# Moving the low-half subtraction to GpSimd, interleaving the gathers with it, and placing two layer outputs in PSUM

A Trainium2 kernel in raw Bass, reviewed for correctness before it was run.

## The reference

~~~python
import numpy as np
import jax
import jax.numpy as jnp
def _softmax(x, axis=-1):
    return jax.nn.softmax(x, axis=axis)
def _gelu(x):
    return jax.nn.gelu(x, approximate=True)
def _silu(x):
    return jax.nn.silu(x)
def _sigmoid(x):
    return jax.nn.sigmoid(x)
def _layernorm(x, axis=-1, eps=1e-05):
    m = jnp.mean(x, axis=axis, keepdims=True)
    v = jnp.var(x, axis=axis, keepdims=True)
    return (x - m) / jnp.sqrt(v + eps)
def _scatter_add(tgt, idx, src, axis=0):
    return tgt.at[idx].add(src)
def _segment_sum(src, seg, n):
    return jax.ops.segment_sum(src, seg, n)
kernel_name = 'mk_dlrm_tower_d1_rec_r8_524a89'
def setup_inputs(seed: int=0):
    np.random.seed(seed)
    _w = jnp.asarray
    def _rec_inputs():
        import jax
        import jax.numpy as jnp
        _tk = jax.random.key(seed)
        dense_ctx = jax.random.normal(jax.random.fold_in(_tk, 190), (512, 16), jnp.float32)
        ids = jnp.stack([jax.random.randint(jax.random.fold_in(_tk, 200 + f), (512,), 0, v, jnp.int32) for f, v in enumerate([1250, 1250, 125000, 1250, 1250, 125000, 125000, 12500, 125000, 1000, 1000, 125000, 1000, 1250, 1000, 12500, 1250, 125000, 1000, 12500, 12500, 12500, 1000, 12500, 12500, 1000, 12500, 1000, 125000, 1000, 1000, 1250, 1000, 1250, 12500, 1250, 1250, 1000, 12500])], axis=1)
        tbl_0 = 0.05 * jax.random.normal(jax.random.fold_in(_tk, 500 + 0), (1250, 16), jnp.float32)
        tbl_1 = 0.05 * jax.random.normal(jax.random.fold_in(_tk, 500 + 1), (1250, 16), jnp.float32)
        tbl_2 = 0.05 * jax.random.normal(jax.random.fold_in(_tk, 500 + 2), (125000, 16), jnp.float32)
        tbl_3 = 0.05 * jax.random.normal(jax.random.fold_in(_tk, 500 + 3), (1250, 16), jnp.float32)
        tbl_4 = 0.05 * jax.random.normal(jax.random.fold_in(_tk, 500 + 4), (1250, 16), jnp.float32)
        tbl_5 = 0.05 * jax.random.normal(jax.random.fold_in(_tk, 500 + 5), (125000, 16), jnp.float32)
        tbl_6 = 0.05 * jax.random.normal(jax.random.fold_in(_tk, 500 + 6), (125000, 16), jnp.float32)
        tbl_7 = 0.05 * jax.random.normal(jax.random.fold_in(_tk, 500 + 7), (12500, 16), jnp.float32)
        tbl_8 = 0.05 * jax.random.normal(jax.random.fold_in(_tk, 500 + 8), (125000, 16), jnp.float32)
        tbl_9 = 0.05 * jax.random.normal(jax.random.fold_in(_tk, 500 + 9), (1000, 16), jnp.float32)
        tbl_10 = 0.05 * jax.random.normal(jax.random.fold_in(_tk, 500 + 10), (1000, 16), jnp.float32)
        tbl_11 = 0.05 * jax.random.normal(jax.random.fold_in(_tk, 500 + 11), (125000, 16), jnp.float32)
        tbl_12 = 0.05 * jax.random.normal(jax.random.fold_in(_tk, 500 + 12), (1000, 16), jnp.float32)
        tbl_13 = 0.05 * jax.random.normal(jax.random.fold_in(_tk, 500 + 13), (1250, 16), jnp.float32)
        tbl_14 = 0.05 * jax.random.normal(jax.random.fold_in(_tk, 500 + 14), (1000, 16), jnp.float32)
        tbl_15 = 0.05 * jax.random.normal(jax.random.fold_in(_tk, 500 + 15), (12500, 16), jnp.float32)
        tbl_16 = 0.05 * jax.random.normal(jax.random.fold_in(_tk, 500 + 16), (1250, 16), jnp.float32)
        tbl_17 = 0.05 * jax.random.normal(jax.random.fold_in(_tk, 500 + 17), (125000, 16), jnp.float32)
        tbl_18 = 0.05 * jax.random.normal(jax.random.fold_in(_tk, 500 + 18), (1000, 16), jnp.float32)
        tbl_19 = 0.05 * jax.random.normal(jax.random.fold_in(_tk, 500 + 19), (12500, 16), jnp.float32)
        tbl_20 = 0.05 * jax.random.normal(jax.random.fold_in(_tk, 500 + 20), (12500, 16), jnp.float32)
        tbl_21 = 0.05 * jax.random.normal(jax.random.fold_in(_tk, 500 + 21), (12500, 16), jnp.float32)
        tbl_22 = 0.05 * jax.random.normal(jax.random.fold_in(_tk, 500 + 22), (1000, 16), jnp.float32)
        tbl_23 = 0.05 * jax.random.normal(jax.random.fold_in(_tk, 500 + 23), (12500, 16), jnp.float32)
        tbl_24 = 0.05 * jax.random.normal(jax.random.fold_in(_tk, 500 + 24), (12500, 16), jnp.float32)
        tbl_25 = 0.05 * jax.random.normal(jax.random.fold_in(_tk, 500 + 25), (1000, 16), jnp.float32)
        tbl_26 = 0.05 * jax.random.normal(jax.random.fold_in(_tk, 500 + 26), (12500, 16), jnp.float32)
        tbl_27 = 0.05 * jax.random.normal(jax.random.fold_in(_tk, 500 + 27), (1000, 16), jnp.float32)
        tbl_28 = 0.05 * jax.random.normal(jax.random.fold_in(_tk, 500 + 28), (125000, 16), jnp.float32)
        tbl_29 = 0.05 * jax.random.normal(jax.random.fold_in(_tk, 500 + 29), (1000, 16), jnp.float32)
        tbl_30 = 0.05 * jax.random.normal(jax.random.fold_in(_tk, 500 + 30), (1000, 16), jnp.float32)
        tbl_31 = 0.05 * jax.random.normal(jax.random.fold_in(_tk, 500 + 31), (1250, 16), jnp.float32)
        tbl_32 = 0.05 * jax.random.normal(jax.random.fold_in(_tk, 500 + 32), (1000, 16), jnp.float32)
        tbl_33 = 0.05 * jax.random.normal(jax.random.fold_in(_tk, 500 + 33), (1250, 16), jnp.float32)
        tbl_34 = 0.05 * jax.random.normal(jax.random.fold_in(_tk, 500 + 34), (12500, 16), jnp.float32)
        tbl_35 = 0.05 * jax.random.normal(jax.random.fold_in(_tk, 500 + 35), (1250, 16), jnp.float32)
        tbl_36 = 0.05 * jax.random.normal(jax.random.fold_in(_tk, 500 + 36), (1250, 16), jnp.float32)
        tbl_37 = 0.05 * jax.random.normal(jax.random.fold_in(_tk, 500 + 37), (1000, 16), jnp.float32)
        tbl_38 = 0.05 * jax.random.normal(jax.random.fold_in(_tk, 500 + 38), (12500, 16), jnp.float32)
        _rk = jax.random.fold_in(_tk, 7)
        W_top1 = 0.05 * jax.random.normal(jax.random.fold_in(_tk, 801), (400, 512), jnp.float32)
        W_top2 = 0.0441942 * jax.random.normal(jax.random.fold_in(_tk, 802), (512, 256), jnp.float32)
        W_top3 = 0.0625 * jax.random.normal(jax.random.fold_in(_tk, 803), (256, 1), jnp.float32)
        b_top1 = jnp.zeros((512,), jnp.float32)
        b_top2 = jnp.zeros((256,), jnp.float32)
        return (dense_ctx, ids, tbl_0, tbl_1, tbl_2, tbl_3, tbl_4, tbl_5, tbl_6, tbl_7, tbl_8, tbl_9, tbl_10, tbl_11, tbl_12, tbl_13, tbl_14, tbl_15, tbl_16, tbl_17, tbl_18, tbl_19, tbl_20, tbl_21, tbl_22, tbl_23, tbl_24, tbl_25, tbl_26, tbl_27, tbl_28, tbl_29, tbl_30, tbl_31, tbl_32, tbl_33, tbl_34, tbl_35, tbl_36, tbl_37, tbl_38, W_top1, b_top1, W_top2, b_top2, W_top3)
    dense_ctx, ids, tbl_0, tbl_1, tbl_2, tbl_3, tbl_4, tbl_5, tbl_6, tbl_7, tbl_8, tbl_9, tbl_10, tbl_11, tbl_12, tbl_13, tbl_14, tbl_15, tbl_16, tbl_17, tbl_18, tbl_19, tbl_20, tbl_21, tbl_22, tbl_23, tbl_24, tbl_25, tbl_26, tbl_27, tbl_28, tbl_29, tbl_30, tbl_31, tbl_32, tbl_33, tbl_34, tbl_35, tbl_36, tbl_37, tbl_38, W_top1, b_top1, W_top2, b_top2, W_top3 = _rec_inputs()
    def _L0_rec_setup():
        import jax, jax.numpy as jnp
        import numpy as np
        M_FIELDS = 39
        EMB_D = 16
        UNITS = [128, 128, 128]
        BATCH = 256
        def _cin_forward(x, ws, bs):
            b, m, D = x.shape
            prev = x
            logit = []
            for k in range(len(ws)):
                h = prev.shape[1]
                z = jnp.einsum('bmd,bhd->bdmh', x, prev).reshape(b, D, m * h)
                t = jnp.einsum('bdc,co->bdo', z, ws[k]) + bs[k]
                t = jnp.transpose(t, (0, 2, 1))
                norm = jnp.sqrt(jnp.sum(t * t, axis=(-2, -1), keepdims=True))
                t = t / norm
                logit.append(t)
                prev = t
            return jnp.sum(jnp.concatenate(logit, axis=1), axis=-1)
        key = jax.random.key(seed)
        ks = jax.random.split(key, 4)
        x = jax.random.normal(ks[0], (BATCH, M_FIELDS, EMB_D), dtype=jnp.float32)
        w0 = jax.random.normal(ks[1], (M_FIELDS * M_FIELDS, UNITS[0]), dtype=jnp.float32) * 0.05
        w1 = jax.random.normal(ks[2], (UNITS[0] * M_FIELDS, UNITS[1]), dtype=jnp.float32) * 0.05
        w2 = jax.random.normal(ks[3], (UNITS[1] * M_FIELDS, UNITS[2]), dtype=jnp.float32) * 0.05
        b0 = jnp.zeros((UNITS[0],), dtype=jnp.float32)
        b1 = jnp.zeros((UNITS[1],), dtype=jnp.float32)
        b2 = jnp.zeros((UNITS[2],), dtype=jnp.float32)
        return {'x': x, 'w0': w0, 'w1': w1, 'w2': w2, 'b0': b0, 'b1': b1, 'b2': b2}
    _L0_rec_all = _L0_rec_setup()
    _L0_rec_in = {k: v for k, v in _L0_rec_all.items() if k in ('w0', 'w1', 'w2', 'b0', 'b1', 'b2')}
    del _L0_rec_all
    return {'dense_ctx': dense_ctx, 'ids': ids, 'tbl_0': tbl_0, 'tbl_1': tbl_1, 'tbl_2': tbl_2, 'tbl_3': tbl_3, 'tbl_4': tbl_4, 'tbl_5': tbl_5, 'tbl_6': tbl_6, 'tbl_7': tbl_7, 'tbl_8': tbl_8, 'tbl_9': tbl_9, 'tbl_10': tbl_10, 'tbl_11': tbl_11, 'tbl_12': tbl_12, 'tbl_13': tbl_13, 'tbl_14': tbl_14, 'tbl_15': tbl_15, 'tbl_16': tbl_16, 'tbl_17': tbl_17, 'tbl_18': tbl_18, 'tbl_19': tbl_19, 'tbl_20': tbl_20, 'tbl_21': tbl_21, 'tbl_22': tbl_22, 'tbl_23': tbl_23, 'tbl_24': tbl_24, 'tbl_25': tbl_25, 'tbl_26': tbl_26, 'tbl_27': tbl_27, 'tbl_28': tbl_28, 'tbl_29': tbl_29, 'tbl_30': tbl_30, 'tbl_31': tbl_31, 'tbl_32': tbl_32, 'tbl_33': tbl_33, 'tbl_34': tbl_34, 'tbl_35': tbl_35, 'tbl_36': tbl_36, 'tbl_37': tbl_37, 'tbl_38': tbl_38, 'W_top1': W_top1, 'b_top1': b_top1, 'W_top2': W_top2, 'b_top2': b_top2, 'W_top3': W_top3, 'L0_rec_w0': _L0_rec_in['w0'], 'L0_rec_w1': _L0_rec_in['w1'], 'L0_rec_w2': _L0_rec_in['w2'], 'L0_rec_b0': _L0_rec_in['b0'], 'L0_rec_b1': _L0_rec_in['b1'], 'L0_rec_b2': _L0_rec_in['b2']}
def reference(dense_ctx, ids, tbl_0, tbl_1, tbl_2, tbl_3, tbl_4, tbl_5, tbl_6, tbl_7, tbl_8, tbl_9, tbl_10, tbl_11, tbl_12, tbl_13, tbl_14, tbl_15, tbl_16, tbl_17, tbl_18, tbl_19, tbl_20, tbl_21, tbl_22, tbl_23, tbl_24, tbl_25, tbl_26, tbl_27, tbl_28, tbl_29, tbl_30, tbl_31, tbl_32, tbl_33, tbl_34, tbl_35, tbl_36, tbl_37, tbl_38, W_top1, b_top1, W_top2, b_top2, W_top3, L0_rec_w0, L0_rec_w1, L0_rec_w2, L0_rec_b0, L0_rec_b1, L0_rec_b2):
    import jax
    import jax.numpy as jnp
    def _L0_rec_ref(x, w0, w1, w2, b0, b1, b2):
        import jax, jax.numpy as jnp
        import numpy as np
        M_FIELDS = 39
        EMB_D = 16
        UNITS = [128, 128, 128]
        BATCH = 256
        def _cin_forward(x, ws, bs):
            b, m, D = x.shape
            prev = x
            logit = []
            for k in range(len(ws)):
                h = prev.shape[1]
                z = jnp.einsum('bmd,bhd->bdmh', x, prev).reshape(b, D, m * h)
                t = jnp.einsum('bdc,co->bdo', z, ws[k]) + bs[k]
                t = jnp.transpose(t, (0, 2, 1))
                norm = jnp.sqrt(jnp.sum(t * t, axis=(-2, -1), keepdims=True))
                t = t / norm
                logit.append(t)
                prev = t
            return jnp.sum(jnp.concatenate(logit, axis=1), axis=-1)
        return _cin_forward(x, [w0, w1, w2], [b0, b1, b2])
    e = jnp.stack([tbl_0[ids[:, 0]], tbl_1[ids[:, 1]], tbl_2[ids[:, 2]], tbl_3[ids[:, 3]], tbl_4[ids[:, 4]], tbl_5[ids[:, 5]], tbl_6[ids[:, 6]], tbl_7[ids[:, 7]], tbl_8[ids[:, 8]], tbl_9[ids[:, 9]], tbl_10[ids[:, 10]], tbl_11[ids[:, 11]], tbl_12[ids[:, 12]], tbl_13[ids[:, 13]], tbl_14[ids[:, 14]], tbl_15[ids[:, 15]], tbl_16[ids[:, 16]], tbl_17[ids[:, 17]], tbl_18[ids[:, 18]], tbl_19[ids[:, 19]], tbl_20[ids[:, 20]], tbl_21[ids[:, 21]], tbl_22[ids[:, 22]], tbl_23[ids[:, 23]], tbl_24[ids[:, 24]], tbl_25[ids[:, 25]], tbl_26[ids[:, 26]], tbl_27[ids[:, 27]], tbl_28[ids[:, 28]], tbl_29[ids[:, 29]], tbl_30[ids[:, 30]], tbl_31[ids[:, 31]], tbl_32[ids[:, 32]], tbl_33[ids[:, 33]], tbl_34[ids[:, 34]], tbl_35[ids[:, 35]], tbl_36[ids[:, 36]], tbl_37[ids[:, 37]], tbl_38[ids[:, 38]]], axis=1)
    z = _L0_rec_ref(e, L0_rec_w0, L0_rec_w1, L0_rec_w2, L0_rec_b0, L0_rec_b1, L0_rec_b2)
    z = z.reshape(z.shape[0], -1)
    h = jnp.concatenate([z, dense_ctx], axis=1)
    h = jnp.maximum(h @ W_top1 + b_top1, 0.0)
    h = jnp.maximum(h @ W_top2 + b_top2, 0.0)
    y = h @ W_top3
    return y
_drawn_inputs = setup_inputs
def setup_inputs(seed=0):
    import zlib
    import numpy as np
    out = dict(_drawn_inputs(seed))
    spreads = {'b_top1': (0.0, 0.1),
     'b_top2': (0.0, 0.1),
     'L0_rec_b0': (0.0, 0.1),
     'L0_rec_b1': (0.0, 0.1),
     'L0_rec_b2': (0.0, 0.1)}
    factors = {'tbl_0': 8.0,
     'tbl_1': 8.0,
     'tbl_2': 8.0,
     'tbl_3': 8.0,
     'tbl_4': 8.0,
     'tbl_5': 8.0,
     'tbl_6': 8.0,
     'tbl_7': 8.0,
     'tbl_8': 8.0,
     'tbl_9': 8.0,
     'tbl_10': 8.0,
     'tbl_11': 8.0,
     'tbl_12': 8.0,
     'tbl_13': 8.0,
     'tbl_14': 8.0,
     'tbl_15': 8.0,
     'tbl_16': 8.0,
     'tbl_17': 8.0,
     'tbl_18': 8.0,
     'tbl_19': 8.0,
     'tbl_20': 8.0,
     'tbl_21': 8.0,
     'tbl_22': 8.0,
     'tbl_23': 8.0,
     'tbl_24': 8.0,
     'tbl_25': 8.0,
     'tbl_26': 8.0,
     'tbl_27': 8.0,
     'tbl_28': 8.0,
     'tbl_29': 8.0,
     'tbl_30': 8.0,
     'tbl_31': 8.0,
     'tbl_32': 8.0,
     'tbl_33': 8.0,
     'tbl_34': 8.0,
     'tbl_35': 8.0,
     'tbl_36': 8.0,
     'tbl_37': 8.0,
     'tbl_38': 8.0,
     'L0_rec_w0': 5.954,
     'L0_rec_w1': 8.0,
     'L0_rec_w2': 8.0}
    for name, (base, spread) in spreads.items():
        noise = np.random.default_rng([zlib.crc32(name.encode()), seed]).standard_normal(out[name].shape)
        drawn = base * np.exp(spread * noise) if base else spread * noise
        out[name] = jnp.asarray(drawn.astype(out[name].dtype))
    for name, factor in factors.items():
        out[name] = (out[name] * factor).astype(out[name].dtype)
    return out
~~~

## The kernel before

This version passed the check below.

~~~python
import concourse.bass as bass
import numpy as np
from concourse import mybir
from contextlib import ExitStack
FIELDS = 39
EMB = 16
BATCH = 512
UNITS = 128
TOP1, TOP2 = 512, 256
CB = 32
CHUNKS = BATCH // CB
ROWS = CB * EMB
GATHERS = 10
SLOT_FIELDS = 128 // CB
LAST_SLOTS = FIELDS * CB - (GATHERS - 1) * 128
OFFSETS = (FIELDS + 1) // 2
PER_TILE = 128 // FIELDS
PAIR_TILES = -(-OFFSETS // PER_TILE)
PAIR_ROWS = PER_TILE * FIELDS
LAST_PAIR_ROWS = (OFFSETS - PER_TILE * (PAIR_TILES - 1)) * FIELDS
PAIR_OFFSETS = list(range(1, OFFSETS)) + [0]
GROUP = 3
CIN_GROUPS = [list(range(g, g + GROUP)) for g in range(0, FIELDS, GROUP)]
PAIR_GROUPS = [[0, 1], [2, 3], [4, 5], [6]]
NG, NP = len(CIN_GROUPS), len(PAIR_GROUPS)
PER_BODY = NG + NP + NG
RING = 5
SPLIT = 12
SPLIT_SLOTS = 3
SPLIT_GROUPS = [(1, i) for i in range(SPLIT)] + [(2, i) for i in range(SPLIT)]
PAIRED = (GROUP - 1) * NG
assert len(SPLIT_GROUPS) % SPLIT_SLOTS == 0
assert PER_BODY % RING == 0 and FIELDS % GROUP == 0
SCRATCH_FIELDS = FIELDS + 5 * SLOT_FIELDS
def cin_kernel(nc, idx_in, base_in, table, ctx_t, w0a, w0b, w1, w2, b0, b1, b2,
               w_top1, b_top1, w_top2, b_top2, w_top3, out):
    f32, f32r, i32 = mybir.dt.float32, mybir.dt.float32r, mybir.dt.int32
    ALU, ACT, AX = mybir.AluOpType, mybir.ActivationFunctionType, mybir.AxisListType
    F32_MAX = float(np.finfo(np.float32).max)
    scratch = nc.dram_tensor("x_scratch", [CHUNKS, SCRATCH_FIELDS * CB, EMB], f32, kind="Internal").ap()
    with ExitStack() as ctx:
        def sb(name, shape, dt=f32):
            return ctx.enter_context(nc.sbuf_tensor(name, shape, dt))
        def pb(name):
            return ctx.enter_context(nc.psum_tensor(name, [128, 512], f32))
        def sem(name):
            return ctx.enter_context(nc.semaphore(name))
        ids_sb = sb("ids_sb", [128, CHUNKS * GATHERS], i32)
        base_sb = sb("base_sb", [128, GATHERS], i32)
        idx = sb("idx", [128, 2, GATHERS], i32)
        gathered = sb("gathered", [128, 2, GATHERS, EMB])
        x_rep = sb("x_rep", [128, ROWS])
        x_rot = sb("x_rot", [128, PAIR_TILES, ROWS])
        x_all = sb("x_all", [128, FIELDS, ROWS])
        z = sb("z", [128, RING, GROUP, ROWS])
        ht = sb("ht", [128, 6, ROWS])
        h0 = ht[:, 0:3, :].rearrange("p k n -> p (k n)")
        t = [ht[:, 5 - k, :] for k in range(3)]
        ssq = sb("ssq", [128, 3, CB])
        dsum = sb("dsum", [128, 3, CB])
        root = sb("root", [128, 3, CB])
        r = sb("r", [128, 3, CB])
        ra = sb("ra", [128, 3, CB])
        rb = sb("rb", [128, 3, CB])
        rc = sb("rc", [128, 3, CB])
        ones = sb("ones", [128, 128])
        w0_sb = sb("w0_sb", [128, PAIR_TILES, UNITS])
        w_sb = {k: sb(f"w{k}_sb", [128, PAIRED + NG - SPLIT, UNITS]) for k in (1, 2)}
        w_hi = {k: sb(f"w{k}_hi", [128, SPLIT, UNITS], f32r) for k in (1, 2)}
        w_lo = {k: sb(f"w{k}_lo", [128, SPLIT, UNITS], f32r) for k in (1, 2)}
        z_hi = sb("z_hi", [128, SPLIT_SLOTS, ROWS], f32r)
        z_lo = sb("z_lo", [128, SPLIT_SLOTS, ROWS], f32r)
        bias = sb("bias", [128, 3])
        top3_sb = sb("top3_sb", [128, TOP2 // 128])
        btop1_sb = sb("btop1_sb", [128, TOP1 // 128])
        btop2_sb = sb("btop2_sb", [128, TOP2 // 128])
        z_tiles = z[:, :, :, :].rearrange("p s j n -> p (s j) n")
        w0b_sb = z_tiles[:, RING * GROUP - 2:RING * GROUP, :].rearrange("p a (b o) -> p (a b) o", o=UNITS)
        w_raw = {1: z_tiles[:, RING * GROUP - 5:RING * GROUP - 2, :],
                 2: ht[:, 2:5, :]}
        w_raw = {k: v.rearrange("p a (b o) -> p (a b) o", o=UNITS)[:, 0:SPLIT, :] for k, v in w_raw.items()}
        h1 = x_all[:, 0:TOP1 // 128, :]
        h2 = x_all[:, TOP1 // 128:TOP1 // 128 + TOP2 // 128, :]
        y_sb = x_all[0:1, 6, :]
        top1_sb = x_all[:, 7:10, :]
        top1c_sb = x_all[0:EMB, 10, :]
        ctx_sb = x_all[0:EMB, 11, :]
        top2_sb = x_all[:, 12:14, :].rearrange("p a (b n) -> p (a b) n", n=TOP2)
        acc = [pb("acc0"), pb("acc1"), pb("acc2")]
        norm2 = pb("norm2")
        top_ps = [pb(f"top{n}") for n in range(TOP1 // 128)]
        u = [top_ps[0], top_ps[1], norm2]
        ids_loaded = sem("ids_loaded")
        idx_made = sem("idx_made")
        gather_done = sem("gather_done")
        scratch_written = sem("scratch_written")
        pairs_loaded = sem("pairs_loaded")
        fields_loaded = [sem(f"fields_loaded{g}") for g in range(NG)]
        w0_loaded = sem("w0_loaded")
        w0_folded = sem("w0_folded")
        bias_loaded = sem("bias_loaded")
        w_loaded = {1: sem("w1_loaded"), 2: sem("w2_loaded")}
        top_loaded = sem("top_loaded")
        top_bias_loaded = sem("top_bias_loaded")
        w_hi_made = sem("w_hi_made")
        w_lo_made = sem("w_lo_made")
        hi_ready = sem("hi_ready")
        lo_ready = sem("lo_ready")
        ones_made = sem("ones_made")
        z_ready = sem("z_ready")
        z_used = sem("z_used")
        scaled = [None, sem("scaled1"), sem("scaled2")]
        biased = [sem(f"biased{k}") for k in range(3)]
        squared = [sem(f"squared{k}") for k in range(3)]
        summed = [sem(f"summed{k}") for k in range(3)]
        norm_done = sem("norm_done")
        root_done = sem("root_done")
        r_step = sem("r_step")
        h_ready = sem("h_ready")
        h1_ps = sem("h1_ps")
        h1_done = sem("h1_done")
        h2_ps = sem("h2_ps")
        h2_done = sem("h2_done")
        y_ps = sem("y_ps")
        y_done = sem("y_done")
        y_stored = sem("y_stored")
        PARTS = [slice(0, BATCH - CB), slice(BATCH - CB, BATCH)]
        PAIR_LOADS = 2 * PER_TILE + 1
        R_STEPS = 4
        def group_no(body, i):
            return body * PER_BODY + (NP + i)
        def groups_through(k, chunk):
            if k == 1:
                return group_no(chunk, NG)
            if k == 0:
                return NP if isinstance(chunk, int) and chunk == 0 else group_no(chunk - 1, NG + NP)
            return group_no(chunk, PER_BODY) - (NP if isinstance(chunk, int) and chunk == CHUNKS - 1 else 0)
        def has_split(k, tiles):
            return k > 0 and tiles[0] // GROUP < SPLIT
        def split_no(c, k, i):
            return c * len(SPLIT_GROUPS) + (k - 1) * SPLIT + i
        def split_slot_free(c, k, i):
            before = (k - 1) * SPLIT + i - SPLIT_SLOTS
            if before < 0:
                if isinstance(c, int) and c == 0:
                    return None
                c = c - 1
            k, i = SPLIT_GROUPS[before]
            if k == 1:
                return group_no(c, i + 1)
            return group_no(c, NG + NP + i + 1) - (NP if isinstance(c, int) and c == CHUNKS - 1 else 0)
        def group_at(c, k, i):
            return i if k == 1 else NG + i + (0 if isinstance(c, int) and c == CHUNKS - 1 else NP)
        def over_bodies(eng, body):
            body(0, True, False)
            with eng.Fori(1, CHUNKS - 1) as c:
                body(c, False, False)
            body(CHUNKS - 1, False, True)
        block = ctx.enter_context(nc.Block())
        @block.gpsimd
        def _(pool):
            nc.gpsimd.memset(ones[:, :], 1.0).then_inc(ones_made, 1)
            def make_rows(c, parity):
                nc.gpsimd.tensor_tensor(out=idx[:, parity, :], in0=ids_sb[:, bass.ds(c * GATHERS, GATHERS)],
                                        in1=base_sb[:, :], op=ALU.add).then_inc(idx_made, 1)
            def gather_chunk(c, parity, last=False):
                if not (isinstance(c, int) and c < 1):
                    pool.wait_ge(gather_done, c * (16 * GATHERS))
                if not (isinstance(c, int) and c < 2):
                    pool.wait_ge(scratch_written, (c - 1) * 48)
                pool.wait_ge(idx_made, c + 1)
                if not last:
                    make_rows(c + 1, 1 - parity)
                for j in range(GATHERS):
                    n = 128 if j < GATHERS - 1 else LAST_SLOTS
                    nc.gpsimd.indirect_dma_start(
                        out=gathered[0:n, parity, j, :], out_offset=None, in_=table[:, :],
                        in_offset=bass.IndirectOffsetOnAxis(ap=idx[0:n, parity, j:j + 1], axis=0)
                    ).then_inc(gather_done, 16)
            pool.wait_ge(ids_loaded, 32)
            make_rows(0, 0)
            gather_chunk(0, 0)
            gather_chunk(1, 1)
            with pool.Fori(2, CHUNKS - 3, 2) as c:
                gather_chunk(c, 0)
                gather_chunk(c + 1, 1)
            gather_chunk(CHUNKS - 2, 0)
            gather_chunk(CHUNKS - 1, 1, last=True)
        @block.sync
        def _(sp):
            def store_chunk(c, parity):
                g = gathered[:, parity, :, :]
                dst = scratch[bass.ds(c, 1), :, :].rearrange("c n e -> (c n) e")
                full = (GATHERS - 1) * 128
                sp.dma_start(dst[0:full, :].rearrange("(j p) e -> p j e", p=128),
                             g[:, 0:GATHERS - 1, :]).then_inc(scratch_written, 16)
                sp.dma_start(dst[full:full + LAST_SLOTS, :].rearrange("(j p) e -> p j e", p=LAST_SLOTS),
                             g[0:LAST_SLOTS, GATHERS - 1:GATHERS, :]).then_inc(scratch_written, 16)
                sp.dma_start(dst[FIELDS * CB:SCRATCH_FIELDS * CB, :].rearrange("(j p) e -> p j e", p=128),
                             g[:, 0:5, :]).then_inc(scratch_written, 16)
            def chunk_rows(c):
                return scratch[bass.ds(c, 1), :, :].rearrange("c (m b) e -> (c m) (b e)", b=CB)
            def load_pairs(c):
                rows = chunk_rows(c)
                for kk in range(PER_TILE):
                    at = slice(kk * FIELDS, (kk + 1) * FIELDS)
                    sp.dma_start(x_rep[at, :], rows[0:FIELDS, :]).then_inc(pairs_loaded, 16)
                    tiles = [PAIR_TILES, PAIR_TILES - 1, PAIR_TILES - 1][kk]
                    first = rows[1 + kk:1 + kk + FIELDS, :]
                    window = bass.AP(first.tensor, first.offset,
                                     [[ROWS, FIELDS], [PER_TILE * ROWS, tiles], [1, ROWS]])
                    sp.dma_start(x_rot[at, 0:tiles, :], window).then_inc(pairs_loaded, 16)
                sp.dma_start(x_rot[FIELDS:2 * FIELDS, PAIR_TILES - 1, :],
                             rows[0:FIELDS, :]).then_inc(pairs_loaded, 16)
            def load_fields(c, g):
                rows = chunk_rows(c)[g * GROUP:(g + 1) * GROUP, :].rearrange("m n -> (m n)")
                sp.dma_start(x_all[:, g * GROUP:(g + 1) * GROUP, :].rearrange("p m n -> p (m n)"),
                             rows.partition_broadcast(128)).then_inc(fields_loaded[g], 16)
            sp.dma_start(ids_sb[:, :], idx_in).then_inc(ids_loaded, 16)
            sp.dma_start(base_sb[:, :], base_in).then_inc(ids_loaded, 16)
            sp.wait_ge(gather_done, 16 * GATHERS)
            store_chunk(0, 0)
            sp.wait_ge(scratch_written, 48)
            load_pairs(0)
            for g in range(NG):
                load_fields(0, g)
            sp.wait_ge(gather_done, 2 * 16 * GATHERS)
            store_chunk(1, 1)
            def next_chunk(c, more, parity=0):
                sp.wait_ge(scratch_written, (c + 2) * 48)
                sp.wait_ge(z_ready, c * PER_BODY + (NP if isinstance(c, int) and c == 0 else NP - NG))
                load_pairs(c + 1)
                for g in range(NG):
                    sp.wait_ge(z_ready, group_no(c, NG + NP + g + 1))
                    load_fields(c + 1, g)
                if more:
                    sp.wait_ge(gather_done, (c + 3) * (16 * GATHERS))
                    store_chunk(c + 2, parity)
            next_chunk(0, True)
            with sp.Fori(1, CHUNKS - 3, 2) as c:
                next_chunk(c, True, 1)
                next_chunk(c + 1, True, 0)
            next_chunk(CHUNKS - 3, True, 1)
            next_chunk(CHUNKS - 2, False)
            sp.wait_ge(z_ready, group_no(CHUNKS - 1, NG + 5))
            sp.dma_start(top1_sb, w_top1[0:3 * 128, :].rearrange("(k p) n -> p k n", p=128)).then_inc(top_loaded, 16)
            sp.dma_start(top1c_sb, w_top1[3 * 128:3 * 128 + EMB, :]).then_inc(top_loaded, 16)
            sp.dma_start(ctx_sb, ctx_t).then_inc(top_loaded, 16)
            sp.dma_start(top2_sb, w_top2.rearrange("(k p) n -> p k n", p=128)).then_inc(top_loaded, 16)
            sp.wait_ge(y_done, 1)
            sp.dma_start(out, y_sb[:, :]).then_inc(y_stored, 16)
            sp.wait_ge(y_stored, 16)
        @block.scalar
        def _(act):
            act.dma_start(w0_sb[0:PAIR_ROWS, :, :], w0a).then_inc(w0_loaded, 16)
            act.dma_start(w0b_sb[0:PAIR_ROWS, 0:PAIR_TILES, :], w0b).then_inc(w0_loaded, 16)
            for k, b in enumerate((b0, b1, b2)):
                act.dma_start(bias[:, k:k + 1], b).then_inc(bias_loaded, 16)
            def load_weights(k, w):
                g = w.rearrange("(g j h) o -> h g j o", j=GROUP, h=UNITS)
                act.dma_start(w_raw[k], g[:, 0:SPLIT, GROUP - 1, :]).then_inc(w_loaded[k], 16)
                for j in range(GROUP - 1):
                    act.dma_start(w_sb[k][:, j:PAIRED:GROUP - 1, :], g[:, :, j, :]).then_inc(w_loaded[k], 16)
                act.dma_start(w_sb[k][:, PAIRED:PAIRED + NG - SPLIT, :],
                              g[:, SPLIT:NG, GROUP - 1, :]).then_inc(w_loaded[k], 16)
            def weights_high(k):
                act.wait_ge(w_loaded[k], 16 * (GROUP + 1))
                nc.scalar.activation(w_hi[k][:, :, :], w_raw[k], ACT.Copy).then_inc(w_hi_made, 1)
            load_weights(1, w1)
            weights_high(1)
            act.wait_ge(pairs_loaded, PAIR_LOADS * 16)
            load_weights(2, w2)
            act.dma_start(top3_sb[:, :], w_top3).then_inc(top_bias_loaded, 16)
            act.dma_start(btop1_sb[:, :], b_top1).then_inc(top_bias_loaded, 16)
            act.dma_start(btop2_sb[:, :], b_top2).then_inc(top_bias_loaded, 16)
            act.wait_ge(bias_loaded, 48)
            def finish(k, c):
                if k == 0:
                    act.wait_ge(z_used, groups_through(0, c))
                    src = acc[0][:, :]
                else:
                    act.wait_ge(scaled[k], c + 1)
                    src = u[k][:, :]
                nc.scalar.activation(t[k], src, ACT.Identity, bias=bias[:, k:k + 1]).then_inc(biased[k], 1)
                act.wait_ge(biased[k], c + 1)
                if k == 0 and not (isinstance(c, int) and c == 0):
                    act.wait_ge(summed[0], c)
                nc.scalar.activation(u[k][:, :], t[k], ACT.Square).then_inc(squared[k], 1)
            def roots(n, ks):
                act.wait_ge(norm_done, n + 1)
                if not (isinstance(n, int) and n == 0):
                    act.wait_ge(r_step, n * R_STEPS)
                nc.scalar.activation(root[:, ks[0]:ks[-1] + 1, :],
                                     norm2[:, ks[0] * CB:(ks[-1] + 1) * CB].rearrange("p (k b) -> p k b", b=CB),
                                     ACT.Sqrt).then_inc(root_done, 1)
            def high(c, k, i):
                q = split_no(c, k, i)
                free = split_slot_free(c, k, i)
                if free is not None:
                    act.wait_ge(z_used, free)
                act.wait_ge(z_ready, group_no(c, group_at(c, k, i)) + 1)
                slot = (NP + group_at(c, k, i)) % RING
                nc.scalar.activation(z_hi[:, ((k - 1) * SPLIT + i) % SPLIT_SLOTS, :], z[:, slot, GROUP - 1, :],
                                     ACT.Copy).then_inc(hi_ready, 1)
            def body(c, first, last):
                for i in range(SPLIT):
                    high(c, 1, i)
                    if i == 3 and not first:
                        finish(2, c - 1)
                    if i == 5 and first:
                        weights_high(2)
                finish(1, c)
                for i in range(SPLIT):
                    high(c, 2, i)
                    if i == 1 and not last:
                        finish(0, c + 1)
                    if i == 8:
                        roots(c + 1, [k for k in range(3) if not (k == 0 and last) and not (k == 2 and first)])
            finish(0, 0)
            roots(0, [0])
            over_bodies(act, body)
            finish(2, CHUNKS - 1)
            roots(CHUNKS + 1, [2])
            act.wait_ge(top_bias_loaded, 3 * 16)
            def relu1(part):
                for n in range(TOP1 // 128):
                    act.wait_ge(h1_ps, part * (TOP1 // 128) + n + 1)
                    nc.scalar.activation(h1[:, n, PARTS[part]], top_ps[n][:, PARTS[part]], ACT.Relu,
                                         bias=btop1_sb[:, n:n + 1]).then_inc(h1_done, 1)
            def relu2(part):
                for n in range(TOP2 // 128):
                    act.wait_ge(h2_ps, part * (TOP2 // 128) + n + 1)
                    nc.scalar.activation(h2[:, n, PARTS[part]], acc[n][:, PARTS[part]], ACT.Relu,
                                         bias=btop2_sb[:, n:n + 1]).then_inc(h2_done, 1)
            relu1(0)
            relu1(1)
            relu2(0)
            relu2(1)
            act.wait_ge(y_ps, 1)
            nc.scalar.copy(y_sb[:, :], acc[2][0:1, :]).then_inc(y_done, 1)
        @block.tensor
        def _(pe):
            def use_group(c, i, k, tiles, chunk):
                g = group_no(c, i)
                slot = (NP + i) % RING
                total = PAIR_TILES if k == 0 else FIELDS
                if tiles[0] == 0 and not (isinstance(chunk, int) and chunk == 0):
                    pe.wait_ge(biased[0] if k == 0 else scaled[k], chunk)
                pe.wait_ge(z_ready, g + 1)
                split = has_split(k, tiles)
                for j, tile in enumerate(tiles[:-1] if split else tiles):
                    rows = 128 if k else (LAST_PAIR_ROWS if tile == PAIR_TILES - 1 else PAIR_ROWS)
                    if k == 0:
                        w = w0_sb[0:rows, tile, :]
                    elif j < GROUP - 1:
                        w = w_sb[k][:, tile // GROUP * (GROUP - 1) + j, :]
                    else:
                        w = w_sb[k][:, PAIRED + tile // GROUP - SPLIT, :]
                    mm = nc.tensor.matmul(acc[k][:, :], w, z[0:rows, slot, j, :],
                                          start=(tile == 0), stop=(tile == total - 1))
                if split:
                    n = tiles[0] // GROUP
                    part = ((k - 1) * SPLIT + n) % SPLIT_SLOTS
                    pe.wait_ge(lo_ready, split_no(c, k, n) + 1)
                    for w, x in ((w_lo, z_hi), (w_hi, z_hi), (w_hi, z_lo)):
                        mm = nc.tensor.matmul(acc[k][:, :], w[k][:, n, :], x[:, part, :],
                                              start=False, stop=(x is z_lo and tiles[-1] == total - 1))
                mm.then_inc(z_used, 1)
            def norms(n, ks, chunks):
                for k, ch in zip(ks, chunks):
                    pe.wait_ge(summed[k], ch + 1)
                if not (isinstance(n, int) and n == 0):
                    pe.wait_ge(r_step, n * R_STEPS)
                nc.tensor.matmul(norm2[:, ks[0] * CB:(ks[-1] + 1) * CB], ones[:, :],
                                 ssq[:, ks[0]:ks[-1] + 1, :].rearrange("p k b -> p (k b)"),
                                 start=True, stop=True).then_inc(norm_done, 1)
            def body(c, first, last):
                if first:
                    pe.wait_ge(w_loaded[1], 16 * (GROUP + 1))
                    pe.wait_ge(w_lo_made, 1)
                for i, tiles in enumerate(CIN_GROUPS):
                    use_group(c, i, 1, tiles, c)
                if not last:
                    for i, tiles in enumerate(PAIR_GROUPS):
                        use_group(c, NG + i, 0, tiles, c + 1)
                skip = NP if last else 0
                if first:
                    pe.wait_ge(w_loaded[2], 16 * (GROUP + 1))
                    pe.wait_ge(w_lo_made, 2)
                for i, tiles in enumerate(CIN_GROUPS):
                    use_group(c, NG + NP - skip + i, 2, tiles, c)
                    if i == 5:
                        ks = [k for k in range(3) if not (k == 0 and last) and not (k == 2 and first)]
                        norms(c + 1, ks, [c + 1 - k for k in ks])
            pe.wait_ge(w0_folded, 2)
            pe.wait_ge(ones_made, 1)
            for i, tiles in enumerate(PAIR_GROUPS):
                use_group(0, i - NP, 0, tiles, 0)
            norms(0, [0], [0])
            over_bodies(pe, body)
            pe.wait_ge(top_loaded, 4 * 16)
            pe.wait_ge(top_bias_loaded, 3 * 16)
            N1, N2 = TOP1 // 128, TOP2 // 128
            feats = [(top1c_sb, ctx_sb)] + \
                    [(top1_sb[:, k, :], h0[:, k * BATCH:(k + 1) * BATCH]) for k in range(3)]
            def top1(part, k):
                w, x = feats[k]
                for n in range(N1):
                    if part and k == 0:
                        pe.wait_ge(h1_done, n + 1)
                    mm = nc.tensor.matmul(top_ps[n][:, PARTS[part]], w[:, n * 128:(n + 1) * 128],
                                          x[:, PARTS[part]], start=(k == 0), stop=(k == 3))
                    if k == 3:
                        mm.then_inc(h1_ps, 1)
            def top2(part):
                for k in range(N1):
                    pe.wait_ge(h1_done, part * N1 + k + 1)
                    if part and k == 0:
                        pe.wait_ge(h2_done, N2)
                    for n in range(N2):
                        mm = nc.tensor.matmul(acc[n][:, PARTS[part]], top2_sb[:, k, n * 128:(n + 1) * 128],
                                              h1[:, k, PARTS[part]], start=(k == 0), stop=(k == N1 - 1))
                        if k == N1 - 1:
                            mm.then_inc(h2_ps, 1)
            def top3(part):
                for k in range(N2):
                    pe.wait_ge(h2_done, part * N2 + k + 1)
                    mm = nc.tensor.matmul(acc[2][0:1, PARTS[part]], top3_sb[:, k:k + 1], h2[:, k, PARTS[part]],
                                          start=(k == 0), stop=(k == N2 - 1))
                return mm
            pe.wait_ge(h_ready, CHUNKS + 1)
            for k in range(2):
                top1(0, k)
            norms(CHUNKS + 1, [2], [CHUNKS - 1])
            for k in range(2, 4):
                top1(0, k)
            pe.wait_ge(h_ready, CHUNKS + 2)
            for k in range(4):
                top1(1, k)
            top2(0)
            top2(1)
            top3(0)
            top3(1).then_inc(y_ps, 1)
        @block.vector
        def _(dve):
            def make_group(c, i, k, tiles, chunk):
                g = group_no(c, i)
                slot = (NP + i) % RING
                n = len(tiles)
                if not (isinstance(g, int) and g < RING):
                    dve.wait_ge(z_used, g + 1 - RING)
                if k == 0:
                    if tiles[0] == 0:
                        dve.wait_ge(pairs_loaded, (chunk + 1) * (PAIR_LOADS * 16))
                    rows = LAST_PAIR_ROWS if tiles[-1] == PAIR_TILES - 1 else PAIR_ROWS
                    a = x_rep[0:rows, :]
                    b = x_rot[0:rows, tiles[0]:tiles[0] + n, :]
                else:
                    if k == 1:
                        dve.wait_ge(fields_loaded[i], (chunk + 1) * 16)
                    if tiles[0] == 0:
                        dve.wait_ge(biased[k - 1], chunk + 1)
                    rows = 128
                    a = t[k - 1]
                    b = x_all[:, tiles[0]:tiles[0] + n, :]
                nc.vector.tensor_tensor(out=z[0:rows, slot, 0:n, :], in0=a.unsqueeze(1).to_broadcast([rows, n, ROWS]),
                                        in1=b, op=ALU.mult).then_inc(z_ready, 1)
            def weights_low(k):
                dve.wait_ge(w_hi_made, k)
                nc.vector.tensor_tensor(out=w_lo[k][:, :, :], in0=w_raw[k], in1=w_hi[k][:, :, :].bitcast(f32),
                                        op=ALU.subtract).then_inc(w_lo_made, 1)
            def low(c, k, i):
                if not 0 <= i < SPLIT:
                    return
                part = ((k - 1) * SPLIT + i) % SPLIT_SLOTS
                slot = (NP + group_at(c, k, i)) % RING
                dve.wait_ge(hi_ready, split_no(c, k, i) + 1)
                nc.vector.tensor_tensor(out=z_lo[:, part, :], in0=z[:, slot, GROUP - 1, :],
                                        in1=z_hi[:, part, :].bitcast(f32), op=ALU.subtract).then_inc(lo_ready, 1)
            def scale(k, c, n):
                dve.wait_ge(z_used, groups_through(k, c))
                dve.wait_ge(r_step, n * R_STEPS)
                nc.vector.tensor_tensor(
                    out=u[k][:, :].rearrange("p (b e) -> p b e", e=EMB),
                    in0=acc[k][:, :].rearrange("p (b e) -> p b e", e=EMB),
                    in1=r[:, k - 1, :].unsqueeze(2).to_broadcast([128, CB, EMB]), op=ALU.mult).then_inc(scaled[k], 1)
            def sums(k, c):
                dve.wait_ge(biased[k], c + 1)
                nc.vector.tensor_reduce(dsum[:, k, :], t[k].rearrange("p (b e) -> p b e", e=EMB), AX.X, ALU.add)
                dve.wait_ge(squared[k], c + 1)
                nc.vector.tensor_reduce(ssq[:, k, :], u[k][:, :].rearrange("p (b e) -> p b e", e=EMB),
                                        AX.X, ALU.add).then_inc(summed[k], 1)
            def reciprocals(n, ks):
                s = slice(ks[0], ks[-1] + 1)
                sq = norm2[:, ks[0] * CB:(ks[-1] + 1) * CB].rearrange("p (k b) -> p k b", b=CB)
                dve.wait_ge(root_done, n + 1)
                nc.vector.reciprocal(ra[:, s, :], root[:, s, :]).then_inc(r_step, 1)
                dve.wait_ge(r_step, n * R_STEPS + 1)
                nc.vector.scalar_tensor_tensor(out=rb[:, s, :], in0=sq, scalar=F32_MAX, in1=ra[:, s, :],
                                               op0=ALU.min, op1=ALU.mult).then_inc(r_step, 1)
                dve.wait_ge(r_step, n * R_STEPS + 2)
                nc.vector.scalar_tensor_tensor(out=rc[:, s, :], in0=rb[:, s, :], scalar=-0.5, in1=ra[:, s, :],
                                               op0=ALU.mult, op1=ALU.mult).then_inc(r_step, 1)
                dve.wait_ge(r_step, n * R_STEPS + 3)
                nc.vector.scalar_tensor_tensor(out=r[:, s, :], in0=rc[:, s, :], scalar=1.5, in1=ra[:, s, :],
                                               op0=ALU.add, op1=ALU.mult).then_inc(r_step, 1)
                dve.wait_ge(r_step, n * R_STEPS + 4)
                k0 = ks[0]
                feats = h0[:, bass.ds(n * CB + k0 * (BATCH - CB), (len(ks) - 1) * (BATCH - CB) + CB)]
                feats = bass.AP(feats.tensor, feats.offset, [feats.ap[0], [BATCH - CB, len(ks)], [1, CB]])
                nc.vector.tensor_tensor(out=feats, in0=r[:, s, :], in1=dsum[:, s, :], op=ALU.mult).then_inc(h_ready, 1)
            def body(c, first, last):
                for i, tiles in enumerate(CIN_GROUPS):
                    make_group(c, i, 1, tiles, c)
                    low(c, 1, i - 1)
                    if i == 7 and first:
                        weights_low(2)
                    if i == 3 and not first:
                        scale(2, c - 1, c + 1)
                    if i == 5 and not first:
                        sums(2, c - 1)
                low(c, 1, NG - 1)
                if not last:
                    for i, tiles in enumerate(PAIR_GROUPS):
                        make_group(c, NG + i, 0, tiles, c + 1)
                skip = NP if last else 0
                scale(1, c, c + 1)
                ks = [k for k in range(3) if not (k == 0 and last) and not (k == 2 and first)]
                for i, tiles in enumerate(CIN_GROUPS):
                    make_group(c, NG + NP - skip + i, 2, tiles, c)
                    low(c, 2, i - 1)
                    if i == 1:
                        sums(1, c)
                    if i == 3 and not last:
                        sums(0, c + 1)
                    if i == 10:
                        reciprocals(c + 1, ks)
                low(c, 2, NG - 1)
            dve.wait_ge(w0_loaded, 32)
            full = slice(0, PAIR_TILES - 1)
            nc.vector.tensor_tensor(out=w0_sb[0:PAIR_ROWS, full, :], in0=w0_sb[0:PAIR_ROWS, full, :],
                                    in1=w0b_sb[0:PAIR_ROWS, full, :], op=ALU.add).then_inc(w0_folded, 1)
            nc.vector.tensor_tensor(out=w0_sb[0:FIELDS, PAIR_TILES - 1, :], in0=w0_sb[0:FIELDS, PAIR_TILES - 1, :],
                                    in1=w0b_sb[0:FIELDS, PAIR_TILES - 1, :], op=ALU.add).then_inc(w0_folded, 1)
            dve.wait_ge(w0_folded, 2)
            weights_low(1)
            for i, tiles in enumerate(PAIR_GROUPS):
                make_group(0, i - NP, 0, tiles, 0)
            sums(0, 0)
            reciprocals(0, [0])
            over_bodies(dve, body)
            scale(2, CHUNKS - 1, CHUNKS + 1)
            sums(2, CHUNKS - 1)
            reciprocals(CHUNKS + 1, [2])
def kernel(**inputs):
    import concourse.bacc as bacc
    from concourse.bass_utils import run_bass_kernel_spmd
    def lay(a):
        return np.ascontiguousarray(a)
    tables = [np.asarray(inputs[f"tbl_{f}"]) for f in range(FIELDS)]
    starts = np.concatenate([[0], np.cumsum([a.shape[0] for a in tables])])[:FIELDS].astype(np.int32)
    slot_fields = GATHERS * SLOT_FIELDS
    def slots(a):
        a = a.reshape(CHUNKS, CB, FIELDS).transpose(0, 2, 1)
        a = np.concatenate([a, np.zeros((CHUNKS, slot_fields - FIELDS, CB), a.dtype)], axis=1)
        a = a.reshape(CHUNKS, GATHERS, SLOT_FIELDS * CB)
        return lay(a.transpose(2, 0, 1).reshape(128, CHUNKS * GATHERS))
    order_a = np.zeros((PAIR_ROWS, PAIR_TILES), np.int64)
    order_b = np.zeros((PAIR_ROWS, PAIR_TILES), np.int64)
    for n, k in enumerate(PAIR_OFFSETS):
        for i in range(FIELDS):
            j = (i + k) % FIELDS
            at = (n % PER_TILE * FIELDS + i, n // PER_TILE)
            order_a[at], order_b[at] = i * FIELDS + j, j * FIELDS + i
    w0 = np.asarray(inputs["L0_rec_w0"])
    arrays = {
        "ids": slots(np.asarray(inputs["ids"])),
        "bases": lay(slots(np.broadcast_to(starts, (BATCH, FIELDS)))[:, 0:GATHERS]),
        "table": lay(np.concatenate(tables, axis=0)),
        "ctx_t": lay(np.asarray(inputs["dense_ctx"]).T),
        "w0a": lay(w0[order_a]),
        "w0b": lay(w0[order_b]),
        "w1": lay(inputs["L0_rec_w1"]),
        "w2": lay(inputs["L0_rec_w2"]),
        "b0": lay(np.asarray(inputs["L0_rec_b0"]).reshape(UNITS, 1)),
        "b1": lay(np.asarray(inputs["L0_rec_b1"]).reshape(UNITS, 1)),
        "b2": lay(np.asarray(inputs["L0_rec_b2"]).reshape(UNITS, 1)),
        "w_top1": lay(inputs["W_top1"]),
        "b_top1": lay(np.asarray(inputs["b_top1"]).reshape(TOP1 // 128, 128).T),
        "w_top2": lay(inputs["W_top2"]),
        "b_top2": lay(np.asarray(inputs["b_top2"]).reshape(TOP2 // 128, 128).T),
        "w_top3": lay(np.asarray(inputs["W_top3"]).reshape(TOP2 // 128, 128).T),
    }
    nc = bacc.Bacc("TRN2", target_bir_lowering=False, num_devices=1)
    args = [nc.dram_tensor(f"in_{name}", a.shape, mybir.dt.from_np(a.dtype), kind="ExternalInput").ap()
            for name, a in arrays.items()]
    args.append(nc.dram_tensor("scores", (1, BATCH), mybir.dt.float32, kind="ExternalOutput").ap())
    cin_kernel(nc, *args)
    got = run_bass_kernel_spmd(nc, [{f"in_{name}": a for name, a in arrays.items()}], core_ids=[0])
    return got.results[0]["scores"].reshape(BATCH, 1)
~~~

## The change

The rewrite takes the `z - z_hi` subtraction off VectorE and gives it to GpSimd, which now walks the chunks in step with the other engines and issues the gather of chunk `c + 2` inside body `c`. The biased layer outputs `t[0]` and `t[1]` move into PSUM banks that only the final tower used, so `ht` shrinks from six rows to four. ScalarE now squares straight from the pre-bias source with the same bias, so it no longer reads `t[k]` back or waits for itself. TensorE then waits on `squared[0]` before it reuses `acc[0]`.

~~~diff
--- before.py
+++ after.py
@@ -52,11 +52,10 @@
         x_rep = sb("x_rep", [128, ROWS])
         x_rot = sb("x_rot", [128, PAIR_TILES, ROWS])
         x_all = sb("x_all", [128, FIELDS, ROWS])
         z = sb("z", [128, RING, GROUP, ROWS])
-        ht = sb("ht", [128, 6, ROWS])
+        ht = sb("ht", [128, 4, ROWS])
         h0 = ht[:, 0:3, :].rearrange("p k n -> p (k n)")
-        t = [ht[:, 5 - k, :] for k in range(3)]
         ssq = sb("ssq", [128, 3, CB])
         dsum = sb("dsum", [128, 3, CB])
         root = sb("root", [128, 3, CB])
         r = sb("r", [128, 3, CB])
@@ -76,9 +75,9 @@
         btop2_sb = sb("btop2_sb", [128, TOP2 // 128])
         z_tiles = z[:, :, :, :].rearrange("p s j n -> p (s j) n")
         w0b_sb = z_tiles[:, RING * GROUP - 2:RING * GROUP, :].rearrange("p a (b o) -> p (a b) o", o=UNITS)
         w_raw = {1: z_tiles[:, RING * GROUP - 5:RING * GROUP - 2, :],
-                 2: ht[:, 2:5, :]}
+                 2: ht[:, 1:4, :]}
         w_raw = {k: v.rearrange("p a (b o) -> p (a b) o", o=UNITS)[:, 0:SPLIT, :] for k, v in w_raw.items()}
         h1 = x_all[:, 0:TOP1 // 128, :]
         h2 = x_all[:, TOP1 // 128:TOP1 // 128 + TOP2 // 128, :]
         y_sb = x_all[0:1, 6, :]
@@ -89,8 +88,9 @@
         acc = [pb("acc0"), pb("acc1"), pb("acc2")]
         norm2 = pb("norm2")
         top_ps = [pb(f"top{n}") for n in range(TOP1 // 128)]
         u = [top_ps[0], top_ps[1], norm2]
+        t = [top_ps[2][:, :], top_ps[3][:, :], ht[:, 3, :]]
         ids_loaded = sem("ids_loaded")
         idx_made = sem("idx_made")
         gather_done = sem("gather_done")
         scratch_written = sem("scratch_written")
@@ -176,17 +176,31 @@
                     nc.gpsimd.indirect_dma_start(
                         out=gathered[0:n, parity, j, :], out_offset=None, in_=table[:, :],
                         in_offset=bass.IndirectOffsetOnAxis(ap=idx[0:n, parity, j:j + 1], axis=0)
                     ).then_inc(gather_done, 16)
+            def low(c, k, i):
+                part = ((k - 1) * SPLIT + i) % SPLIT_SLOTS
+                slot = (NP + group_at(c, k, i)) % RING
+                pool.wait_ge(hi_ready, split_no(c, k, i) + 1)
+                nc.gpsimd.tensor_tensor(out=z_lo[:, part, :], in0=z[:, slot, GROUP - 1, :],
+                                        in1=z_hi[:, part, :].bitcast(f32), op=ALU.subtract).then_inc(lo_ready, 1)
+            def body(c, parity, gather=True, last=False):
+                for k in (1, 2):
+                    for i in range(SPLIT):
+                        low(c, k, i)
+                        if k == 1 and i == 5 and gather:
+                            gather_chunk(c + 2, parity, last)
             pool.wait_ge(ids_loaded, 32)
             make_rows(0, 0)
             gather_chunk(0, 0)
             gather_chunk(1, 1)
-            with pool.Fori(2, CHUNKS - 3, 2) as c:
-                gather_chunk(c, 0)
-                gather_chunk(c + 1, 1)
-            gather_chunk(CHUNKS - 2, 0)
-            gather_chunk(CHUNKS - 1, 1, last=True)
+            body(0, 0)
+            with pool.Fori(1, CHUNKS - 4, 2) as c:
+                body(c, 1)
+                body(c + 1, 0)
+            body(CHUNKS - 3, 1, True, True)
+            body(CHUNKS - 2, 0, False)
+            body(CHUNKS - 1, 1, False)
         @block.sync
         def _(sp):
             def store_chunk(c, parity):
                 g = gathered[:, parity, :, :]
@@ -281,12 +295,11 @@
                 else:
                     act.wait_ge(scaled[k], c + 1)
                     src = u[k][:, :]
                 nc.scalar.activation(t[k], src, ACT.Identity, bias=bias[:, k:k + 1]).then_inc(biased[k], 1)
-                act.wait_ge(biased[k], c + 1)
                 if k == 0 and not (isinstance(c, int) and c == 0):
                     act.wait_ge(summed[0], c)
-                nc.scalar.activation(u[k][:, :], t[k], ACT.Square).then_inc(squared[k], 1)
+                nc.scalar.activation(u[k][:, :], src, ACT.Square, bias=bias[:, k:k + 1]).then_inc(squared[k], 1)
             def roots(n, ks):
                 act.wait_ge(norm_done, n + 1)
                 if not (isinstance(n, int) and n == 0):
                     act.wait_ge(r_step, n * R_STEPS)
@@ -344,9 +357,9 @@
                 g = group_no(c, i)
                 slot = (NP + i) % RING
                 total = PAIR_TILES if k == 0 else FIELDS
                 if tiles[0] == 0 and not (isinstance(chunk, int) and chunk == 0):
-                    pe.wait_ge(biased[0] if k == 0 else scaled[k], chunk)
+                    pe.wait_ge(squared[0] if k == 0 else scaled[k], chunk)
                 pe.wait_ge(z_ready, g + 1)
                 split = has_split(k, tiles)
                 for j, tile in enumerate(tiles[:-1] if split else tiles):
                     rows = 128 if k else (LAST_PAIR_ROWS if tile == PAIR_TILES - 1 else PAIR_ROWS)
@@ -468,16 +481,8 @@
             def weights_low(k):
                 dve.wait_ge(w_hi_made, k)
                 nc.vector.tensor_tensor(out=w_lo[k][:, :, :], in0=w_raw[k], in1=w_hi[k][:, :, :].bitcast(f32),
                                         op=ALU.subtract).then_inc(w_lo_made, 1)
-            def low(c, k, i):
-                if not 0 <= i < SPLIT:
-                    return
-                part = ((k - 1) * SPLIT + i) % SPLIT_SLOTS
-                slot = (NP + group_at(c, k, i)) % RING
-                dve.wait_ge(hi_ready, split_no(c, k, i) + 1)
-                nc.vector.tensor_tensor(out=z_lo[:, part, :], in0=z[:, slot, GROUP - 1, :],
-                                        in1=z_hi[:, part, :].bitcast(f32), op=ALU.subtract).then_inc(lo_ready, 1)
             def scale(k, c, n):
                 dve.wait_ge(z_used, groups_through(k, c))
                 dve.wait_ge(r_step, n * R_STEPS)
                 nc.vector.tensor_tensor(
@@ -511,32 +516,28 @@
                 nc.vector.tensor_tensor(out=feats, in0=r[:, s, :], in1=dsum[:, s, :], op=ALU.mult).then_inc(h_ready, 1)
             def body(c, first, last):
                 for i, tiles in enumerate(CIN_GROUPS):
                     make_group(c, i, 1, tiles, c)
-                    low(c, 1, i - 1)
                     if i == 7 and first:
                         weights_low(2)
                     if i == 3 and not first:
                         scale(2, c - 1, c + 1)
                     if i == 5 and not first:
                         sums(2, c - 1)
-                low(c, 1, NG - 1)
                 if not last:
                     for i, tiles in enumerate(PAIR_GROUPS):
                         make_group(c, NG + i, 0, tiles, c + 1)
                 skip = NP if last else 0
                 scale(1, c, c + 1)
                 ks = [k for k in range(3) if not (k == 0 and last) and not (k == 2 and first)]
                 for i, tiles in enumerate(CIN_GROUPS):
                     make_group(c, NG + NP - skip + i, 2, tiles, c)
-                    low(c, 2, i - 1)
                     if i == 1:
                         sums(1, c)
                     if i == 3 and not last:
                         sums(0, c + 1)
                     if i == 10:
                         reciprocals(c + 1, ks)
-                low(c, 2, NG - 1)
             dve.wait_ge(w0_loaded, 32)
             full = slice(0, PAIR_TILES - 1)
             nc.vector.tensor_tensor(out=w0_sb[0:PAIR_ROWS, full, :], in0=w0_sb[0:PAIR_ROWS, full, :],
                                     in1=w0b_sb[0:PAIR_ROWS, full, :], op=ALU.add).then_inc(w0_folded, 1)
~~~

## The check

The check is the build for the chip, then a run in the instruction-level simulator with its race detector on. The run must end, and the outputs must be finite and agree with the reference within bounds. The ways it can end:

A. it passes
B. a data race: two accesses to the same memory (SBUF, PSUM or DRAM) that nothing orders, a PSUM bank conflict among them
C. a semaphore race: a wait that different increments can meet, or an increment or clear that is not ordered with a wait and can change what the wait sees
D. deadlock or hang: instructions wait on each other for ever, whether the build finds the cycle, the simulator stops, or the run times out
E. NaN or inf turns up in an output or on the way
F. wrong values: finite, but they differ from the reference by more than the check allows
G. a read of memory that was never written or still holds another tile's data, or an access out of bounds
H. the build refuses the kernel: no space, an operand or instruction that the hardware rules do not allow, or a check of the builder such as low-precision accumulation
I. the chip stops the program with an error

## The review, before the run

**t[0] and t[1] in PSUM (`top_ps[2]`, `top_ps[3]`).** ScalarE writes each in `finish`, and VectorE reads it in `make_group` and `sums` after `biased[k]`.
- `finish(0, c + 1)` waits `z_used` up to `group_no(c, NG + NP)`. That lies behind every layer-1 group that read the old `t[0]`.
- `finish(1, c)` waits `scaled[1]`, which VectorE raises after all layer-2 groups of chunk c-1.
- `Square` no longer touches `t[k]`, so ScalarE and VectorE never read one of these banks together.
- At the tail, `reciprocals(CHUNKS, …)` raises `h_ready` to 17 at i == 10, while groups 11 and 12 still read `t[1]`. TensorE has waited `z_ready` for both groups before `top1`, so this is safe.
- Each VectorE instruction still has one PSUM tensor input, because `x_all` is in SBUF.

**acc[0].** `Square` now reads it, and TensorE's wait became `squared[0]` at `chunk`. `finish(0, c)` brings the count to c+1, and the groups of chunk c+1 wait for c+1. That `finish` runs in ScalarE body c-1, so there is no cycle. In `top2`, `h1_done` comes after the last `Square`.

**u[1], u[2].** `Identity` reads `u[k]`, then `Square` reads and overwrites `u[k]` in place. The `biased` wait between them is gone. This is a write after a read on one in-order engine, with no read after write, because the new source is not `t[k]`. The Trainium skill's PSUM page calls ScalarE's queue strict FIFO. This place deserves the least trust, since it is safe only if the detector accepts engine order here.

**norm2.** `scale(2)`, `finish(2)`, `sums(2)`, `norms`, `roots` and `reciprocals` remain chained by `scaled`, `squared`, `summed`, `norm_done`, `root_done` and `r_step`.

**ht.** `w_raw[2]` is `ht[:, 1:4, :]`, which is 12 blocks and equals `SPLIT`. It overlaps `h0` rows 1 and 2 and `t[2]`.
- Row 1 is first written by `reciprocals(1, [0, 1])`, whose offset 32 + 480 = 512 is row 1, column 0. That follows `weights_low(2)`, which waited `w_hi_made` for 2.
- `reciprocals(0, [0])` touches only row 0.
- `t[2]` is first written after `scaled[2]`, in body 1.

**z, z_hi, z_lo.** GpSimd waits `hi_ready`, and ScalarE had waited `z_ready` and the `z_used` of three splits earlier. `z_lo` reuse is therefore ordered. TensorE waits `lo_ready` before its `z_used`, so ring reuse by VectorE and `z_hi` reuse by ScalarE both cover the GpSimd read. There are 24 increments of `lo_ready` per chunk from one engine in order, and `split_no(c, k, n) + 1` matches.

**GpSimd trips.** CHUNKS is 16, and `Fori(1, 12, 2)` gives 1, 3, …, 11, hence bodies 1 to 12. With 0, 13, 14 and 15 all sixteen run. Gathers are 0, 1, then 2 to 15, with parity c mod 2, and the last one skips `make_rows`. `group_at` sees integer 15 in the last body, so its shorter slot offset is used.

**Deadlock.** `gather_chunk(c + 2)` in body c needs `scratch_written` at (c+1)*48, which is the store of chunk c at the end of `next_chunk(c - 2)`. That needs body c-2 built and the gather of chunk c from GpSimd body c-2. Both are earlier. `load_pairs(c + 1)` needs the gather from body c-1. No wait points forward. For c = 0 the stores of chunks 0 and 1 are in the preamble.

**VectorE without its `hi_ready` waits.** Every remaining VectorE read of what ScalarE wrote has its own wait: `biased`, `squared`, `root_done` or `w_hi_made`.

**Build and numerics.** GpSimd touches no PSUM. It writes a float32r output from fp32 inputs, a form VectorE used before, so a GpSimd dtype rule is the remaining build doubt. (src + bias)² equals t², and t stays fp32. PSUM still takes eight banks.

A 71%, B 14%, C 2%, D 3%, E 1%, F 2%, G 1%, H 5%, I 1%.

Forecast: A

## The result

The version passed the check.

## An earlier try

An earlier version of this change failed with a data race:

~~~text
PsumBankConflict: PSUM bank conflict (core 0): Activation READ(top2) and the earlier DVE READ(top2) both use PSUM bank 6, partitions 0-31, and nothing orders them: the earlier instruction is DVE instruction #8 and engine Activation is only synchronized with DVE instructions through #7. Two engines may not access one 2048-byte PSUM bank within the same 32-partition quadrant at the same time, reads included and whether or not their bytes overlap (here partitions 0-127 on DVE and 0-127 on Activation): the bank is one single-ported RAM per partition and the hardware does not arbitrate. On trn2 the NEFF runs to completion and NRT reports TRAINIUM_NC_ERROR_TYPE_PSUM_COLLISION (NRT_EXEC_COMPLETED_WITH_ERR, code 1004), a colliding read can return corrupted data and a colliding Activation or DVE write is mostly dropped; measured for every pairing of a PE write, an Activation read or write and a DVE read or write in one block, clean across quadrants and across banks. Order the two with a semaphore wait, or put them on different banks. (neuron-cc's scheduler fences such pairs, in a pass concourse does not run; Tile serializes the accesses to each PSUM bank.)
[cut]
~~~

From that version to this one:

~~~diff
--- before.py
+++ after.py
@@ -296,10 +296,9 @@
                     act.wait_ge(scaled[k], c + 1)
                     src = u[k][:, :]
                 nc.scalar.activation(t[k], src, ACT.Identity, bias=bias[:, k:k + 1]).then_inc(biased[k], 1)
-                act.wait_ge(biased[k], c + 1)
                 if k == 0 and not (isinstance(c, int) and c == 0):
                     act.wait_ge(summed[0], c)
-                nc.scalar.activation(u[k][:, :], t[k], ACT.Square).then_inc(squared[k], 1)
+                nc.scalar.activation(u[k][:, :], src, ACT.Square, bias=bias[:, k:k + 1]).then_inc(squared[k], 1)
             def roots(n, ks):
                 act.wait_ge(norm_done, n + 1)
                 if not (isinstance(n, int) and n == 0):
@@ -359,7 +358,7 @@
                 slot = (NP + i) % RING
                 total = PAIR_TILES if k == 0 else FIELDS
                 if tiles[0] == 0 and not (isinstance(chunk, int) and chunk == 0):
-                    pe.wait_ge(biased[0] if k == 0 else scaled[k], chunk)
+                    pe.wait_ge(squared[0] if k == 0 else scaled[k], chunk)
                 pe.wait_ge(z_ready, g + 1)
                 split = has_split(k, tiles)
                 for j, tile in enumerate(tiles[:-1] if split else tiles):
~~~

## Which parts matter

Each of these was run through the same check:

- the change without its part at lines 184 to 288 (from `with pool.Fori(2, CHUNKS - 3, 2) as c:`) of the kernel before: failed with a data race ("PsumBankConflict: PSUM bank conflict (core 0): Activation READ(top2) and the earlier DVE READ(top2) both use PSUM bank 6, partitions 0-31, and nothing orders them: the earlier instruction is DVE instruction #8 and engine Activation is only synchronized with DVE instructions through #7. Two engines may not access one 2048-byte PSUM bank within the same 32-partition quadrant at the same time, reads included and whether or not their bytes overlap (here partitions 0-127 on DVE and 0-127 on Activation): the bank is one single-ported RAM per partition and the ")
- the change without its part at lines 348 to 479 (from `pe.wait_ge(biased[0] if k == 0 else scaled[k], chunk)`) of the kernel before: passed the check

## Why

**t[0] and t[1] in PSUM.** This is the place that two failing runs decide. `t[0]` is now `top_ps[2]`, the bank named in the message. In the earlier try ScalarE still ran `nc.scalar.activation(u[k][:, :], t[k], ACT.Square)`. Both that read and VectorE's `nc.vector.tensor_reduce(dsum[:, k, :], t[k]…` in `sums` were released by the same `biased[k]`, so nothing ordered the two readers.

Counting VectorE compute instructions from 1: two weight folds, `weights_low(1)`, four pair groups (#4 to #7), then the `dsum` reduce of `sums(0, 0)` as #8. This agrees with "only synchronized with DVE instructions through #7": `finish(0, 0)` had waited for `z_used` of the four pair groups. With `t` in SBUF, as in the kernel before, two readers were harmless.

The fix squares `src` with the same bias, so in `finish` ScalarE reads `acc[0]` or `u[k]` and only writes the `t` banks. Leaving out the part at lines 184 to 288 restores the `Square` from `t[k]` and gives the same conflict. That part also holds the GpSimd loop, so this run says nothing about the loop.

**Overwriting the t banks.** `finish(0, c + 1)` waits `z_used` up to `group_no(c, NG + NP)`. The `z_ready` counts behind that come after VectorE's layer-1 reads in body c and after `sums(0, c)`, which runs in body c-1 (the preamble for c = 0). `finish(1, c + 1)` waits `scaled[1]`, which VectorE raises after the layer-2 groups and `sums(1, c)` of body c. A wait too weak to cover those reads could let ScalarE write under a VectorE read (not run).

**acc[0].** `Square` now reads it after `biased[0]` has been raised, so TensorE's wait became `squared[0]`. The run without the part at lines 348 to 479, which restores `biased[0]` (and a VectorE `low` that nothing calls), still passed, so the order here does not need the stronger wait. The code shows another path: `sums(0, c)` waits `squared[0]`, later VectorE groups raise `z_ready`, and TensorE waits for those before it restarts `acc[0]` for the next chunk. For chunk 1 the path runs through `sums(0, 0)` in the preamble and the layer-1 groups of body 0.

**u[1] and u[2] in place.** `Identity` reads `u[k]`, then `Square` reads and overwrites it with no wait between. The later instruction consumes nothing the earlier one wrote. The pass shows only that the detector does not report this pair, in which `Square` itself reads the same `u[k]` that it overwrites.

**z, z_hi, z_lo.** ScalarE raises `hi_ready`, GpSimd subtracts and raises `lo_ready`, and TensorE waits for it before raising `z_used`. Reuse of the ring by VectorE and of `z_hi` by ScalarE waits on `z_used`, so both cover the GpSimd read. `z_lo` is covered through ScalarE's `z_used` wait ahead of `hi_ready`.

**The GpSimd walk.** Bodies 0, then 1 to 12 from `Fori(1, CHUNKS - 4, 2)`, then 13, 14 and 15 make sixteen, with 24 increments of `lo_ready` each. `gather_chunk(c + 2)` needs the store of chunk c, issued at the end of `next_chunk(c - 2)` or, for chunks 0 and 1, in SP's preamble. All of that comes earlier in code order.

**ht.** `w_raw[2]` now covers row 1, first written by `reciprocals(1, [0, 1])` at column 32 + 480 = 512. On VectorE this follows `weights_low(2)`, which waited `w_hi_made` for 2. `t[2]`, in row 3, is first written in body 1.

Apart from the two conflicts and the `squared[0]` run, these orders rest on reading and on the pass as a whole. No run removed any of them singly.

## On a chip

No chip run is shown. The Trainium skill's PSUM page calls ScalarE's queue strict FIFO, which by itself does not show the unwaited in-place `Square` on `u[k]` to be safe, and the pass shows only that the detector does not report it. Whether GpSimd's subtraction with a float32r output gives the same bits on the chip, and what the new division of work does to the run time, rest on nothing shown.

## The review in hindsight

The forecast was right. The step that decided it was "`Square` no longer touches `t[k]`, so ScalarE and VectorE never read one of these banks together." Both failing runs turn on exactly that point, and the review treated two readers of one PSUM bank as a conflict.

Three smaller points. The review put least trust in the in-place overwrite of `u[1]` and `u[2]`, and the detector did not report it. The conflict in the other runs came from the old `Square` reading `t[k]`, which this version does not have.

For `acc[0]` it rested on "TensorE's wait became `squared[0]` at `chunk`". The version with `biased[0]` passed as well, so that wait is not the only order. Following `sums(0, …)`, which waits `squared[0]`, into the next `z_ready` would have shown the second path.

For the overwrite of `t[0]` it named only the layer-1 groups as readers and left out `sums(0, c)`. That read is earlier still, so the conclusion stands.

## What to carry to other kernels

When a tensor moves from SBUF to PSUM, list its readers again: two engines released by one semaphore may both read an SBUF tensor, but on one PSUM bank and quadrant even two reads by different engines are a conflict if nothing orders them. One cure is to let the second engine recompute from a source in another bank, as `Square` does here with the same bias. Then check who may overwrite that source, and follow the waits through other engines, since a path may already order it.
